# A change to a kernel

A Trainium2 kernel in raw Bass. Each change is traced through the code before it is run; then its result is given, and at the end why.

## The inputs

From the reference program:

~~~python
kernel_name = 'mk_gnn_preln_d2_gnn_r32_42a811'
~~~

The reference program's inputs, by name, type and shape:

~~~text
x: float32 [3125, 256]
src: int32 [50000]
dst: int32 [50000]
edge_attr_64: float32 [50000, 64]
edge_type_64: int32 [50000]
L0_gnn_W1: float32 [320, 256]
L0_gnn_b1: float32 [256]
L0_gnn_W2: float32 [256, 256]
L0_gnn_b2: float32 [256]
L0_gnn_Wg: float32 [320, 256]
L0_gnn_bg: float32 [256]
L0_gnn_gamma: float32 [256]
L0_gnn_beta: float32 [256]
L1_gnn_query_emb: float32 [256]
L1_gnn_Wq: float32 [256, 256]
L1_gnn_bq: float32 [256]
L1_gnn_Wk: float32 [256, 256]
L1_gnn_bk: float32 [256]
L1_gnn_Wv: float32 [256, 256]
L1_gnn_bv: float32 [256]
L1_gnn_rel_w: float32 [64, 64]
L1_gnn_Wo: float32 [256, 256]
L1_gnn_bo: float32 [256]
L1_gnn_gamma: float32 [256]
L1_gnn_beta: float32 [256]
~~~

## The kernel

This version passes the check below. Parts that the changes do not touch are left out, as marked.

~~~python
import concourse.bass as bass
from concourse import mybir
from contextlib import ExitStack
NODES, EDGES, HID, EDGE_DIM, RELS, HEADS = 3125, 50000, 256, 64, 64, 4
P = 128
HEAD = HID // HEADS
CHUNK = 256
CHUNKS = -(-EDGES // CHUNK)
WINDOWS = -(-NODES // P)
WPAD = WINDOWS + WINDOWS % 2
BLOCKS = CHUNKS + WINDOWS - 1
HALF_C = CHUNKS // 2
# ... lines 13 to 15 left out
BIG = 1e30
EPS = 1e-5
SLOTS = 4
EARLY = 13
SHARES = 64
# ... lines 21 to 36 stand in the diff
    ds = bass.ds
    edge_in_tab = nc.dram_tensor("edge_in_tab", (WPAD * P, 2 * HID), f32, kind="Internal").ap()
    kv_tab = nc.dram_tensor("kv_tab", (WPAD * P, KVW), f32, kind="Internal").ap()
    row_tab = nc.dram_tensor("row_tab", (BLOCKS, 2, 2 * CHUNK), bf16, kind="Internal").ap()
    step_tab = nc.dram_tensor("step_tab", (BLOCKS, HEADS, CHUNK + 1), f32, kind="Internal").ap()
    rows_tab = nc.dram_tensor("rows_tab", (2, P, WPAD * HID), f32, kind="Internal").ap()
    ctx = ExitStack()
    with ctx:
        def sem(name):
            return ctx.enter_context(nc.semaphore(name))
        def sems(name, n):
            return [sem(f"{name}{i}") for i in range(n)]
        def sb(where, name, shape, dt):
            return where.enter_context(nc.sbuf_tensor(name, shape, dt))
# ... lines 51 to 53 left out
        iota_node = sb(ctx, "iota_node", [P, P], f32)
        iota_part = sb(ctx, "iota_part", [P, 1], f32)
        eps_col = sb(ctx, "eps_col", [P, 1], f32)
        one_col = sb(ctx, "one_col", [P, 1], f32)
# ... lines 58 to 63 left out
        rel_col = sb(ctx, "rel_col", [P, BLOCKS, 2], f32)
        slot_i = sb(ctx, "slot_i", [1, BLOCKS], i32)
# ... lines 66 to 69 left out
        ht_hi = sb(ctx, "ht_hi", [P, 2, 2, P], f32r)
        ht_lo = sb(ctx, "ht_lo", [P, 2, 2, P], f32r)
# ... lines 72 to 74 left out
        l0 = ExitStack()
        with l0:
            gath = sb(l0, "gath", [P, SLOTS, 2, 2 * HID], f32)
            w_edge_hi = sb(l0, "w_edge_hi", [P, 2 * HID], f32r)
            w_edge_lo = sb(l0, "w_edge_lo", [P, 2 * HID], f32r)
            w2_hi = sb(l0, "w2_hi", [P, 2, HID], f32r)
            w2_lo = sb(l0, "w2_lo", [P, 2, HID], f32r)
            b2_parts = sb(l0, "b2_parts", [2 * SHARES, HID], f32r)
            ea_in = sb(l0, "ea_in", [P, SLOTS, CHUNK], f32)
            ea_parts = sb(l0, "ea_parts", [P, SLOTS, CHUNK], f32r)
            relu_hi = sb(l0, "relu_hi", [P, 2, 2 * CHUNK], f32r)
            relu_lo = sb(l0, "relu_lo", [P, 2, 2 * CHUNK], f32r)
            gate = sb(l0, "gate", [P, 2, 2 * HID], f32)
            gate_in = sb(l0, "gate_in", [P, 2, 2 * HID], f32)
            msg_hi = sb(l0, "msg_hi", [P, 2, 2, HID], f32r)
# ... lines 90 to 95 stand in the diff
            jump = sb(l0, "jump", [HALF_C, 2], f32)
            first_b = sb(l0, "first_b", [HALF_C, 2], f32)
            last_b = sb(l0, "last_b", [HALF_C, 2], f32)
            src_chunk = sb(l0, "src_chunk", [P, CHUNKS, 2], i32)
            ones_c = sb(l0, "ones_c", [P, CHUNK], f32)
            win_f = sb(l0, "win_f", [1, BLOCKS], f32)
            neg_off = sb(l0, "neg_off", [1, BLOCKS], f32)
            pro = ExitStack()
            with pro:
                dst_row = sb(pro, "dst_row", [HALF_B, 2, CHUNK], f32)
                far_row = sb(pro, "far_row", [HALF_B, 2, CHUNK], f32)
                step_row = sb(pro, "step_row", [HALF_B, 2, CHUNK + 1], f32)
# ... lines 108 to 122 left out
            msg = sb(l0, "msg", [P, MSGS, 2 * HID], f32)
        l1 = ExitStack()
        with l1:
# ... lines 126 to 141 left out
            with qt:
                q_tab = sb(qt, "q_tab", [P, WINDOWS, 2, HID], f32r)
                a0 = ExitStack()
                with a0:
                    wqkv_hi = sb(a0, "wqkv_hi", [P, 2, 3 * HID], f32r)
                    wqkv_lo = sb(a0, "wqkv_lo", [P, 2, 3 * HID], f32r)
                    b_qkv_sb = sb(a0, "b_qkv_sb", [P, 3 * HID], f32)
                    qkv_row = sb(a0, "qkv_row", [P, 2, KVW + HID], f32)
# ... lines 150 to 155 stand in the diff
                    s_row = sb(a1, "s_row", [P, CHUNK], f32)
                    carry = sb(a1, "carry", [HEADS, 2, BATCH], f32)
                    carry_col = sb(a1, "carry_col", [P, 2], f32)
                    top = sb(a1, "top", [HEADS, 2], f32)
                    factor = sb(a1, "factor", [P, HEADS], f32)
                    weight_col = sb(a1, "weight_col", [P, 2, 2, ROWS], f32)
                    weighted = sb(a1, "weighted", [P, 2, 2, VALW], f32)
                    hot1 = sb(a1, "hot1", [P, 2, 2, P], f32)
# ... lines 164 to 180 left out
        def kept(slot, first, n):
            if slot < KEEP - 12:
                return kept_more[:, slot, :].rearrange("p (i f) -> p i f", i=2)[:, :, first:first + n]
            at = slot - (KEEP - 12)
# ... lines 185 to 191 stand in the diff
        pool_step, consts, act_consts = sem("pool_step"), sem("consts"), sem("act_consts")
        d_step, a_step = sem("d_step"), sem("a_step")
        counted, cumulated, sel_ready, rows_ready, off_ready, cols_ready, meta_ready = (
            sem(n) for n in ("counted", "cumulated", "sel_ready", "rows_ready", "off_ready", "cols_ready", "meta_ready"))
        w_hi_done, w_lo_done, wqkv_hi_done, wqkv_lo_done, bo_hi_done, bo_lo_done = (
            sem(n) for n in ("w_hi_done", "w_lo_done", "wqkv_hi_done", "wqkv_lo_done", "bo_hi_done", "bo_lo_done"))
        var_done, std_done, norm_done = sem("var_done"), sem("std_done"), sem("norm_done")
        h_done, ht_ready, ht_hi_done, ht_lo_done, proj_ready, row_ready = (
            sem(n) for n in ("h_done", "ht_ready", "ht_hi_done", "ht_lo_done", "proj_ready", "row_ready"))
        row_stored = sems("row_stored", 2)
        gath_in, ea_arrived = sems("gath_in", SLOTS), sems("ea_arrived", SLOTS)
        idx_done, ea_hi_done, ea_lo_done, z_ready, relu_hi_done, relu_lo_done, gate_done, core_ready = (
            sem(n) for n in ("idx_done", "ea_hi_done", "ea_lo_done", "z_ready", "relu_hi_done", "relu_lo_done",
                             "gate_done", "core_ready"))
# ... lines 206 to 211 stand in the diff
            sem(n) for n in ("h2_done", "ht2_ready", "ht2_hi_done", "ht2_lo_done", "qkv_ready", "qkv_done",
                             "q_hi_done", "q_lo_done"))
        kv_stored = sems("kv_stored", 2)
        brow_in, kept_in = sems("brow_in", BROWS), sems("kept_in", BATCH)
        idx1_done, hot_t_done, key_ready, key_copied, query_fetched, query_ready, prod_done, scores_ready = (
            sem(n) for n in ("idx1_done", "hot_t_done", "key_ready", "key_copied", "query_fetched", "query_ready",
                             "prod_done", "scores_ready"))
        far_done, steps_known, steps_out, steps_arrived = sem("far_done"), sem("steps_known"), sem("steps_out"), sems("steps_arrived", 2)
        scores_copied, local_done, ends_done, ends_ready, ran, carried, topped, shrunk, carry_done, carry_ready = (
            sem(n) for n in ("scores_copied", "local_done", "ends_done", "ends_ready", "ran", "carried", "topped", "shrunk",
                             "carry_done", "carry_ready"))
        col_done, forth_done, back_done, max_done, exp_done, factor_done, expt_ready, weights_done, rescaled = (
            sem(n) for n in ("col_done", "forth_done", "back_done", "max_done", "exp_done", "factor_done", "expt_ready",
                             "weights_done", "rescaled"))
        weighted_done, hot1_done, agg_ready, agg_added = (
            sem(n) for n in ("weighted_done", "hot1_done", "agg_ready", "agg_added"))
        rows_saved, rows_back = sems("rows_saved", 2), sem("rows_back")
        v_arrived, y_stored = sems("v_arrived", 2), sem("y_stored")
        ow_in, inv_done, mean_done, mix_done, mt_ready, mt_hi_done, mt_lo_done, o_ready, o_done = (
            sem(n) for n in ("ow_in", "inv_done", "mean_done", "mix_done", "mt_ready", "mt_hi_done", "mt_lo_done",
                             "o_ready", "o_done"))
        x2_normed, x2_scaled, x2_scaled_early, y_early_done, y_late_done = (
            sem(n) for n in ("x2_normed", "x2_scaled", "x2_scaled_early", "y_early_done", "y_late_done"))
        idx_seen, rel_in, rel_done, agg_zero = sem("idx_seen"), sem("rel_in"), sem("rel_done"), sem("agg_zero")
        segments_known = sem("segments_known")
        def after(engine, signal, n):
            if not isinstance(n, int) or n > 0:
                engine.wait_ge(signal, n)
        def pipeline(engine, stages, count, body, straight=False):
            rounds = count // body
            def step(k, u):
                for stage, lag in stages:
                    if isinstance(k, int) and not 0 <= body * k + u - lag < count:
                        continue
                    stage(k + (u - lag) // body, (u - lag) % body)
            peeled = -(-max(lag for _, lag in stages) // body) + 1
            for k in range(peeled):
                for u in range(body):
                    step(k, u)
            if straight:
                for k in range(peeled, rounds):
                    for u in range(body):
                        step(k, u)
            else:
                with engine.Fori(peeled, rounds) as k:
                    for u in range(body):
                        step(k, u)
# ... lines 259 to 277 stand in the diff
        block = ctx.enter_context(nc.Block())
        @block.sync
        def _(sp):
            for kind, array in enumerate((src, dst, etype)):
                sp.dma_start(nat_i[:, kind, :, :], array[0:CHUNKS, :].rearrange("(g p) e -> p g e", g=2)).then_inc(nat_in, 16)
            with nc.allow_non_contiguous_dma(reason="one number a chunk"):
                sp.dma_start(ends_i[:, 2, :], dst[1:CHUNKS + 1, 0:1].rearrange("(g p) o -> p (g o)", g=2)).then_inc(nat_in, 16)
# ... lines 285 to 288 left out
            for half in range(2):
                rows = slice(half * EDGE_DIM, (half + 1) * EDGE_DIM)
                sp.dma_start(w_edge[rows, 0:HID], w1[HID:HID + EDGE_DIM, :]).then_inc(w_in, 16)
                sp.dma_start(w_edge[rows, HID:], wg[HID:HID + EDGE_DIM, :]).then_inc(w_in, 16)
# ... lines 293 to 302 left out
            for r in range(2):
                for h in range(HEADS):
                    sp.dma_start(step_tab[r * HALF_B:(r + 1) * HALF_B, h, :], step_row[:, r, :]).then_inc(steps_out, 16)
            def store_rows(k, q):
# ... lines 307 to 314 stand in the diff
                    sp.dma_start(ea_in[half * EDGE_DIM:(half + 1) * EDGE_DIM, slot, :], chunk).then_inc(ea_arrived[slot], 16)
            chunks_and_blocks(sp, [(load_edges, 0, CHUNKS)])
            sp.wait_ge(sum_added, BLOCKS)
            sp.dma_start(wqkv_sb, wqkv.rearrange("(c p) n -> p c n", p=P)).then_inc(rel_in, 16)
# ... lines 319 to 321 left out
            def store_keys_values(k, q):
                w = 2 * k + q
                sp.wait_ge(qkv_done, w + 1)
                sp.dma_start(kv_tab[ds(w * P, P), :], qkv_row[:, q, 0:KVW]).then_inc(kv_stored[q], 16)
# ... lines 326 to 335 left out
            def load_block_row(k, q):
                b = KEEP * k + q
                slot = q % BROWS
                after(sp, hot_t_done, b - BROWS + 1)
                for half in range(2):
                    sp.dma_start(block_row[half * RELS:(half + 1) * RELS, slot, :, :].rearrange("p k e -> p (k e)"),
                                 row_tab[ds(b, 1), half, :].to_broadcast([RELS, 2 * CHUNK])).then_inc(brow_in[slot], 16)
            def load_steps(k, q):
                if q % BATCH == 0:
                    g, half = 2 * k + q // BATCH, q // BATCH
                    after(sp, max_done, g - 1)
                    sp.dma_start(steps_in[0:ROWS, half, :], step_tab[ds(KEEP * k + q, BATCH), :, :].rearrange("b h e -> (b h) e")).then_inc(steps_arrived[half], 16)
# ... lines 348 to 360 left out
            for w in range(WINDOWS):
                rows = min(P, NODES - w * P)
# ... lines 363 to 369 left out
        def _(pool):
            steps = [0]
            def step(ins):
                steps[0] += 1
                ins.then_inc(pool_step, 1)
                pool.wait_ge(pool_step, steps[0])
# ... lines 376 to 472 left out
            g.tensor_tensor(xs_back[:], xs_back[:], ln1_sb[:, 1:2, :].to_broadcast([P, WINDOWS, HID]), ALU.add).then_inc(beta1_added, 1)
            pool.wait_ge(inv_done, 1)
            for w in range(WINDOWS):
                heads = agg[:, w, :].rearrange("p (h d) -> p h d", h=HEADS)[:, :, 0:HEAD]
                g.tensor_tensor(heads, heads, inv[:, w, :].unsqueeze(2).to_broadcast([P, HEADS, HEAD]), ALU.mult).then_inc(mean_done, 1)
            pool.wait_ge(beta1_added, 1)
            for w in range(EARLY + 1):
                if w < EARLY:
                    pool.wait_ge(x2_normed, w + 1)
                    g.tensor_tensor(hs_back[:, w, :], hs_back[:, w, :], ln1_sb[:, 0, :], ALU.mult).then_inc(x2_scaled_early, 1)
                if w >= 1:
                    pool.wait_ge(x2_scaled_early, w)
                    g.tensor_tensor(hs_back[:, w - 1, :], hs_back[:, w - 1, :], xs_back[:, w - 1, :], ALU.add).then_inc(y_early_done, 1)
        @block.scalar
        def _(act):
# ... lines 488 to 491 left out
            s.copy(w_node_hi[:], w_node[:]).then_inc(w_hi_done, 1)
            s.copy(w_edge_hi[:], w_edge[:]).then_inc(w_hi_done, 1)
            s.copy(w2_hi[:], w2_sb[:]).then_inc(w_hi_done, 1)
            s.copy(b2_parts[:], b2_sb[:]).then_inc(w_hi_done, 1)
            def normed(done):
                def stage(k, q):
                    w = 2 * k + q
                    s.activation(hs[:, ds(w, 1), :].rearrange("p o f -> p (o f)"),
                                 xs[:, ds(w, 1), :].rearrange("p o f -> p (o f)"), ACT.Relu,
                                 bias=shift[:, ds(w, 1)], scale=rstd[:, ds(w, 1)]).then_inc(done, 1)
                return stage
            def high_rows(k, q):
# ... lines 504 to 506 left out
                s.copy(ht_hi[:, q, :, :], bank[q][:, 0:HID].rearrange("p (c n) -> p c n", c=2)).then_inc(ht_hi_done, 1)
            def far_rows(k, q):
                if isinstance(k, int) and k == 0 and q == 0:
                    act.wait_ge(meta_ready, 1)
                    s.mul(far_row[:].rearrange("p r e -> p (r e)"), bank[2][0:HALF_B, :], FAR_APART).then_inc(far_done, 1)
            act.wait_ge(var_done, 1)
# ... lines 513 to 552 stand in the diff
            s.activation(std[:], mean_var[:, :, 1], ACT.Sqrt, bias=eps_col[:]).then_inc(std_done, 1)
            act.wait_ge(norm_done, 2)
            def norm_messages(k, q):
                w = 2 * k + q
                rows = hs[:, ds(w, 1), :].rearrange("p o f -> p (o f)")
                s.activation(rows, rows, ACT.Identity, bias=shift[:, ds(w, 1)], scale=rstd[:, ds(w, 1)]).then_inc(n1_done, 1)
            pipeline(act, [(norm_messages, 0)], WPAD, 2, straight=True)
            act.wait_ge(var_done, 3)
            s.activation(std[:], mean_var[:, :, 1], ACT.Sqrt, bias=eps_col[:]).then_inc(std_done, 1)
# ... lines 562 to 575 left out
            def high_parts(k, q):
# ... lines 577 to 580 left out
                s.mul(q_tab[:, ds(w, 1), 0, :].rearrange("p o f -> p (o f)"), qkv_row[:, q, KVW:], 1 / HEAD ** 0.5).then_inc(q_hi_done, 1)
            pipeline(act, [(enhance, 1), (normed(h2_done), 0), (high_parts, 3)], WPAD, 2)
            def fetch_query(k, q):
# ... lines 584 to 586 left out
                s.copy(q_now[:, q % 2, :, :].rearrange("p t f -> p (t f)"),
                       q_tab[:, ds(w, 1), :, :].rearrange("p o t f -> p (o t f)")).then_inc(query_fetched, 1)
            def copy_keys(k, q):
                b = KEEP * k + q
                act.wait_ge(key_ready, b + 1)
                s.copy(kept(q, 0, CHUNK), bank[q % 2][:].rearrange("p (c e) -> p c e", c=2)).then_inc(key_copied, 1)
            def copy_scores(k, q):
                if q % BATCH == BATCH - 1:
# ... lines 595 to 597 left out
                    s.copy(s_row[:], bank[4][:, 0:CHUNK]).then_inc(scores_copied, 1)
            def exponents(k, q):
# ... lines 600 to 606 left out
            def copy_weights(k, q):
                if q % BATCH == BATCH - 1:
                    g, half = 2 * k + q // BATCH, q // BATCH
                    act.wait_ge(expt_ready, g + 1)
                    after(act, weighted_done, BATCH * (g - 1))
# ... lines 612 to 618 stand in the diff
            def deviation(n, some):
                act.wait_ge(var_done, n)
                s.activation(std[:, some], mean_var[:, some, 1], ACT.Sqrt, bias=eps_col[:]).then_inc(std_done, 1)
            def norm_output(w):
                s.activation(hs_back[:, w, :], hs_back[:, w, :], ACT.Identity, bias=shift[:, w:w + 1], scale=rstd[:, w:w + 1]).then_inc(x2_normed, 1)
            for w in range(WINDOWS):
                act.wait_ge(mt_ready, w + 1)
                after(act, o_ready, w - 1)
                s.copy(ht_hi[:, w % 2, :, :], bank[w % 2][:, 0:HID].rearrange("p (c n) -> p c n", c=2)).then_inc(mt_hi_done, 1)
# ... lines 628 to 641 left out
        def _(dve):
            v = nc.vector
            steps = [0]
            def step(ins):
                steps[0] += 1
                ins.then_inc(d_step, 1)
                dve.wait_ge(d_step, steps[0])
# ... lines 649 to 655 left out
            v.scalar_tensor_tensor(count[:], in0=ends_w[:, 1, :], scalar=1.0, in1=ends_w[:, 0, :], op0=ALU.add, op1=ALU.subtract).then_inc(counted, 1)
            v.scalar_tensor_tensor(jump[:], in0=ends_w[:, 2, :], scalar=-1.0, in1=ends_w[:, 1, :], op0=ALU.add, op1=ALU.subtract).then_inc(counted, 1)
# ... lines 658 to 674 left out
            v.tensor_tensor(w_node_lo[:], w_node[:], w_node_hi[:], ALU.subtract).then_inc(w_lo_done, 1)
            v.tensor_tensor(w_edge_lo[:], w_edge[:], w_edge_hi[:], ALU.subtract)
            v.tensor_tensor(b2_parts[SHARES:, :], b2_sb[SHARES:, :], b2_parts[SHARES:, :], ALU.subtract)
            v.tensor_tensor(w2_lo[:], w2_sb[:], w2_hi[:], ALU.subtract).then_inc(w_lo_done, 1)
# ... lines 679 to 689 left out
            def scale_and_shift(n, some=slice(0, WPAD)):
                dve.wait_ge(std_done, n)
                step(v.reciprocal(rstd[:, some], std[:, some]))
                v.scalar_tensor_tensor(shift[:, some], in0=mean_var[:, some, 0], scalar=-1.0, in1=rstd[:, some], op0=ALU.mult, op1=ALU.mult).then_inc(norm_done, 1)
# ... lines 694 to 705 left out
            v.tensor_scalar(row_b[:, :, 1, 1, :], types, float(RELS), None, ALU.add)
            v.tensor_copy(row_b[:, :, 0, 0, :], dst_row[:])
            v.tensor_copy(row_b[:, :, 1, 0, :], dst_row[:]).then_inc(meta_ready, 1)
            def low_rows(k, q):
                w = 2 * k + q
                dve.wait_ge(ht_hi_done, w + 1)
                v.tensor_tensor(ht_lo[:, q, :, :], bank[q][:, 0:HID].rearrange("p (c n) -> p c n", c=2), ht_hi[:, q, :, :],
                                ALU.subtract).then_inc(ht_lo_done, 1)
            def add_bias(k, q):
                w = 2 * k + q
                dve.wait_ge(proj_ready, w + 1)
                if not isinstance(w, int) or w >= 2:
# ... lines 718 to 758 stand in the diff
                                    (low_message, 3, BLOCKS), (add_sums, 4, BLOCKS)])
            dve.wait_ge(sum_added, BLOCKS)
            statistics(hs)
            scale_and_shift(2)
            def scale(k, q):
                w = 2 * k + q
                dve.wait_ge(n1_done, w + 1)
                rows = hs[:, ds(w, 1), :].rearrange("p o f -> p (o f)")
                v.tensor_tensor(rows, rows, ln0_sb[:, 0, :], ALU.mult).then_inc(scaled_done, 1)
# ... lines 768 to 786 left out
            def qkv_bias(k, q):
# ... lines 788 to 796 left out
                v.tensor_tensor(qkv_row[:, q, KVW:], bank[4 + q][:, 0:HID], b_qkv_sb[:, 2 * HID:], ALU.add).then_inc(qkv_done, 1)
            def low_parts(k, q):
                w = 2 * k + q
                if isinstance(w, int) and w >= WINDOWS:
                    return
                dve.wait_ge(q_hi_done, w + 1)
                hi, lo = (q_tab[:, ds(w, 1), t, :].rearrange("p o f -> p (o f)") for t in range(2))
                v.scalar_tensor_tensor(lo, in0=qkv_row[:, q, KVW:], scalar=1 / HEAD ** 0.5, in1=hi,
                                       op0=ALU.mult, op1=ALU.subtract).then_inc(q_lo_done, 1)
            dve.wait_ge(consts, 2)
            pipeline(dve, [(low_enhanced, 0), (qkv_bias, 1), (low_parts, 2)], WPAD, 2)
            def one_hot_t(k, q):
# ... lines 809 to 815 stand in the diff
                b = KEEP * k + q
                dve.wait_ge(key_copied, b + 1)
                dve.wait_ge(query_ready, b + 1)
                v.tensor_tensor(kept(q, 0, CHUNK), bank[2 + q % 2][:].rearrange("p (c e) -> p c e", c=2), kept(q, 0, CHUNK), ALU.mult).then_inc(prod_done, 1)
            def local_maxima(k, q):
# ... lines 821 to 826 left out
                v.tensor_tensor_scan(m_row[0:ROWS, 0, :], steps_in[0:ROWS, half, 0:CHUNK], s_row[0:ROWS, :], -BIG, ALU.add, ALU.max)
                v.tensor_tensor_scan(m_row[0:ROWS, 1, ::-1], steps_in[0:ROWS, half, CHUNK:0:-1], s_row[0:ROWS, ::-1], -BIG, ALU.add, ALU.max).then_inc(local_done, 1)
# ... lines 829 to 833 left out
            def running_maxima(k, q):
# ... lines 835 to 842 left out
                v.tensor_tensor_scan(run_max[:, half, 1, BATCH - 1::-1], through[:, 1, ds(first, BATCH)], bank[5][0:HEADS, 2 * BATCH - 1:BATCH - 1:-1],
                                     -BIG, ALU.add, ALU.max).then_inc(ran, 1)
# ... lines 845 to 856 left out
                v.tensor_scalar(top[:, 1:2], run_max[:, half, 0, 0:1], top[:, 0:1], follows[:, ds(first, 1)], ALU.subtract, ALU.mult).then_inc(shrunk, 1)
                dve.wait_ge(shrunk, g + 1)
                v.tensor_scalar(shrink[0:HEADS, :], ident[0:HEADS, 0:HEADS], top[:, 1:2], None, ALU.mult).then_inc(carry_done, 1)
            def segment_maxima(k, q):
# ... lines 861 to 868 left out
                v.tensor_tensor_scan(m_row[0:ROWS, 1, ::-1], steps_in[0:ROWS, half, CHUNK:0:-1], m_row[0:ROWS, 0, ::-1], carry_col[0:ROWS, 1:2], ALU.add, ALU.max).then_inc(back_done, 1)
                dve.wait_ge(back_done, g + 1)
                v.tensor_tensor(m_row[0:ROWS, 0, :], s_row[0:ROWS, :], m_row[0:ROWS, 1, :], ALU.subtract).then_inc(max_done, 1)
            def weight_values(k, q):
                b = KEEP * k + q
                half, turn = q // BATCH, q % BATCH
                dve.wait_ge(weights_done, 2 * k + half + 1)
                after(dve, agg_ready, b - 1)
                v.tensor_tensor(weighted[:, q % 2, :, :].rearrange("p i (h d) -> p i h d", h=HEADS),
                                kept(q, HID, VALW).rearrange("p i (h d) -> p i h d", h=HEADS),
                                weight_col[:, half, :, HEADS * turn:HEADS * (turn + 1)].unsqueeze(3).to_broadcast([P, 2, HEADS, HEADW]),
                                ALU.mult).then_inc(weighted_done, 1)
            def one_hot1(k, q):
# ... lines 882 to 886 left out
            def rescale(k, q):
# ... lines 888 to 893 left out
                rows = agg[:, ds(w, 1), :].rearrange("p o (h d) -> p (o h) d", h=HEADS)
                v.tensor_tensor(rows, rows, factor[:].unsqueeze(2).to_broadcast([P, HEADS, HEADW]), ALU.mult).then_inc(rescaled, 1)
            def add_agg(k, q):
# ... lines 897 to 903 left out
                rows = agg[:, ds(w, 1), :].rearrange("p o f -> p (o f)")
                v.tensor_tensor(rows, rows, bank[6 + q % 2][:, 0:VALW], ALU.add).then_inc(agg_added, 1)
            node_phase_over(dve)
            dve.wait_ge(consts, 2)
            v.tensor_reduce(out=head_of[:, 0:HEADS], in_=ident[:].rearrange("p (j h) -> p h j", h=HEADS), axis=AX.X, op=ALU.add)
            v.tensor_reduce(out=turn_of[:], in_=ident[:, 0:ROWS].rearrange("p (j h) -> p j h", h=HEADS), axis=AX.X, op=ALU.add).then_inc(consts, 1)
# ... lines 910 to 916 stand in the diff
            step(v.tensor_scalar(empty[:], sums, 0.0, None, ALU.is_equal))
            step(v.tensor_tensor(denom[:], sums, empty[:], ALU.add))
            v.reciprocal(inv[:], denom[:]).then_inc(inv_done, 1)
            dve.wait_ge(bo_hi_done, 2)
            v.tensor_tensor(b_o_parts[SHARES:, :], b_o_sb[SHARES:, :], b_o_parts[SHARES:, :], ALU.subtract)
            v.tensor_tensor(wo_lo[:], wo_sb[:], wo_hi[:], ALU.subtract).then_inc(bo_lo_done, 1)
            def mix(w):
# ... lines 924 to 927 left out
                v.scalar_tensor_tensor(heads(mixed[:, w % 2, :]), in0=heads(v_in[:, w % 2, :]), scalar=empty[:, w, 0:1], in1=heads(agg[:, w, :]),
                                       op0=ALU.mult, op1=ALU.add).then_inc(mix_done, 1)
            def low_mixed(w):
                dve.wait_ge(mt_hi_done, w + 1)
                v.tensor_tensor(ht_lo[:, w % 2, :, :], bank[w % 2][:, 0:HID].rearrange("p (c n) -> p c n", c=2),
                                ht_hi[:, w % 2, :, :], ALU.subtract).then_inc(mt_lo_done, 1)
            def add_h(w):
                dve.wait_ge(o_ready, w + 1)
                v.tensor_tensor(hs_back[:, w, :], hs_back[:, w, :], bank[2 + w % 2][:, 0:HID], ALU.add).then_inc(o_done, 1)
# ... lines 937 to 951 left out
            for w in range(EARLY, WINDOWS + 1):
                if w < WINDOWS:
                    dve.wait_ge(x2_normed, w + 1)
                    v.tensor_tensor(hs_back[:, w, :], hs_back[:, w, :], ln1_sb[:, 0, :], ALU.mult).then_inc(x2_scaled, 1)
                if w > EARLY:
                    dve.wait_ge(x2_scaled, w - EARLY)
                    v.tensor_tensor(hs_back[:, w - 1, :], hs_back[:, w - 1, :], xs_back[:, w - 1, :], ALU.add).then_inc(y_late_done, 1)
        @block.tensor
        def _(pe):
            def mm(out_, lhs, rhs, start, stop):
                return nc.tensor.matmul(out_, lhsT=lhs, rhs=rhs, start=start, stop=stop)
# ... lines 963 to 1005 left out
            def transpose_rows(rows, source_done, freed, ready):
                def stage(k, q):
                    w = 2 * k + q
                    pe.wait_ge(source_done, w + 1)
                    after(pe, freed, w - 1)
                    for c in range(2):
                        last = tr(bank[q][:, c * P:(c + 1) * P], rows[:, w, c * P:(c + 1) * P], c == 0, c == 1)
                    last.then_inc(ready, 1)
                return stage
            def three_products(to, q, hi, lo, cols, stop=True):
                for c in range(2):
                    mm(to, ht_hi[:, q, c, :], hi[:, c, cols], c == 0, False)
                    mm(to, ht_hi[:, q, c, :], lo[:, c, cols], False, False)
                    last = mm(to, ht_lo[:, q, c, :], hi[:, c, cols], False, stop and c == 1)
# ... lines 1020 to 1022 left out
                pe.wait_ge(ht_lo_done, w + 1)
                after(pe, row_ready, w - 1)
                three_products(bank[4 + q][:], q, w_node_hi, w_node_lo, slice(0, 2 * HID)).then_inc(proj_ready, 1)
            pe.wait_ge(w_lo_done, 2)
            pipeline(pe, [(transpose_rows(hs, h_done, ht_lo_done, ht_ready), 0), (project_nodes, 1)], WPAD, 2, straight=True)
# ... lines 1028 to 1068 stand in the diff
            pe.wait_ge(rel_in, 4 * 16)
            def project_qkv(k, q):
                w = 2 * k + q
                pe.wait_ge(ht2_lo_done, w + 1)
                after(pe, qkv_done, w - 1)
# ... lines 1074 to 1076 left out
            pipeline(pe, [(transpose_rows(hs, h2_done, ht2_lo_done, ht2_ready), 0), (project_qkv, 1)], WPAD, 2, straight=True)
# ... lines 1078 to 1080 left out
            def keys_and_queries(k, q):
# ... lines 1082 to 1085 left out
                for c in range(2):
                    to = bank[q % 2][:, c * CHUNK:(c + 1) * CHUNK]
# ... lines 1088 to 1093 left out
                for c in range(2):
                    to = bank[2 + q % 2][:, c * CHUNK:(c + 1) * CHUNK]
                    for t in range(2):
                        last = mm(to, q_now[:, q % 2, t, c * P:(c + 1) * P], hot_t(q)[:, 0, :], t == 0, t == 1)
                last.then_inc(query_ready, 1)
            def add_heads(k, q):
                b = KEEP * k + q
                g, turn = 2 * k + q // BATCH, q % BATCH
# ... lines 1102 to 1110 left out
            def ends_of_rows(k, q):
                if q % BATCH == BATCH - 1:
# ... lines 1113 to 1115 left out
                    mm(bank[5][:, 0:2 * BATCH], head_of[:], row_ends[:].rearrange("p i j -> p (i j)"), True, True).then_inc(ends_ready, 1)
            def carry_to_rows(k, q):
                if q % BATCH == BATCH - 1:
# ... lines 1119 to 1121 left out
                    mm(bank[5][:, 40:40 + HEADS], first_hot[:], shrink[:], True, True).then_inc(carry_ready, 1)
            def weights_to_columns(k, q):
# ... lines 1124 to 1130 left out
            def aggregate(k, q):
                b = KEEP * k + q
                pe.wait_ge(hot1_done, b + 1)
                pe.wait_ge(weighted_done, b + 1)
                after(pe, agg_added, b - 1)
                for i in range(2):
# ... lines 1137 to 1143 stand in the diff
            for w in range(WINDOWS + 2):
                if w < WINDOWS:
                    q = w % 2
                    pe.wait_ge(mix_done, w + 1)
                    after(pe, mt_lo_done, w - 1)
# ... lines 1149 to 1151 left out
                if w >= 2:
# ... lines 1153 to 1155 left out
                    to = bank[2 + q][:, 0:HID]
                    three_products(to, q, wo_hi, wo_lo, slice(0, HID), stop=False)
                    mm(to, share[:], b_o_parts[:], False, True).then_inc(o_ready, 1)
def kernel(x, src, dst, edge_attr_64, edge_type_64, L0_gnn_W1, L0_gnn_b1, L0_gnn_W2, L0_gnn_b2, L0_gnn_Wg, L0_gnn_bg,
# ... lines 1160 to 1165 left out
    def rows(a, n, fill):
# ... lines 1167 to 1201 left out
~~~

## The check

Each version is built for the chip and then run in the instruction-level simulator with its race detector on. The run must end, and the outputs must be finite and agree with the reference within bounds. A version can fail by a data race, a semaphore race, a deadlock, NaN or inf, wrong values, a read of memory that it has not written, or a refusal by the build. The simulator fills memory that was never written with NaN and refuses most reads of bytes that still belong to an earlier tile.

## Change 1, to the kernel above

~~~diff
--- before.py
+++ after.py
@@ -21,16 +21,16 @@
 HEADW = HEAD + 1
 VALW = HEADS * HEADW
 KVW = HID + VALW
-BATCH = 11
+BATCH = 10
 BATCHES = BLOCKS // BATCH
 ROWS = BATCH * HEADS
 KEEP = 2 * BATCH
-BROWS = 2
+BROWS = 4
 MSGS = 32
 LATE = WINDOWS - 1
 FIRST_COL = HEADS * BATCH - 2
 FAR_APART = 2.0 ** 100
-assert CHUNKS % 2 == 0 and CHUNKS % (2 * SLOTS) == SLOTS and MSGS % SLOTS == 0 and MSGS > LATE + 4 and BLOCKS % KEEP == 0 and KEEP % BROWS == 0
+assert CHUNKS % (2 * SLOTS) == SLOTS and MSGS % SLOTS == 0 and MSGS > LATE + 4 and BLOCKS % KEEP == 0 and KEEP % BROWS == 0
 def build(nc, x, src, dst, etype, ea, w1, wg, b_cat, w2, b2, ln0, query_col, wqkv, b_qkv, rel, wo, b_o, ln1, out):
     f32, i32, f32r, bf16 = mybir.dt.float32, mybir.dt.int32, mybir.dt.float32r, mybir.dt.bfloat16
     ALU, ACT, AX = mybir.AluOpType, mybir.ActivationFunctionType, mybir.AxisListType
@@ -90,6 +90,7 @@
             msg_lo = sb(l0, "msg_lo", [P, 2, 2, HID], f32r)
             dist = sb(l0, "dist", [P, 2, 2, P], f32)
             hot = sb(l0, "hot", [P, 2, 2, P], f32r)
+            hot_late = sb(l0, "hot_late", [P, 2, 2, P], f32)
             ends_i = sb(l0, "ends_i", [HALF_C, 3, 2], i32)
             ends_w = sb(l0, "ends_w", [HALF_C, 3, 2], f32)
             count = sb(l0, "count", [HALF_C, 2], f32)
@@ -150,6 +151,7 @@
                 a1 = ExitStack()
                 with a1:
                     kept_more = sb(a1, "kept_more", [P, KEEP - 12, 2 * KVW], f32)
+                    hot_more = sb(a1, "hot_more", [P, 2, 2, CHUNK], f32r)
                     idx1 = sb(a1, "idx1", [P, 2, BATCH, 2], i32)
                     block_row = sb(a1, "block_row", [P, BROWS, 2, CHUNK], bf16)
                     q_now = sb(a1, "q_now", [P, 2, 2, HID], f32r)
@@ -185,7 +187,9 @@
             rows = (xs if at < 6 else hs)[:].rearrange("p w f -> p (w f)")
             return rows[:, (at % 6) * 2 * KVW:(at % 6 + 1) * 2 * KVW].rearrange("p (i f) -> p i f", i=2)[:, :, first:first + n]
         def hot_t(turn):
-            return (ht_hi if turn % 2 == 0 else ht_lo)[:].rearrange("p q c n -> p (q c n)").rearrange("p (k e) -> p k e", k=2)
+            if turn % 4 >= 2:
+                return hot_more[:, turn % 2, :, :]
+            return (ht_hi if turn % 4 == 0 else ht_lo)[:].rearrange("p q c n -> p (q c n)").rearrange("p (k e) -> p k e", k=2)
         m_row, through = ln0_sb, ends_row
         bank = [ctx.enter_context(nc.psum_tensor(f"bank{i}", [P, 512], f32)) for i in range(8)]
         nat_in, x_in, w_in, lw_in, row_out = sem("nat_in"), sem("x_in"), sem("w_in"), sem("lw_in"), sem("row_out")
@@ -206,6 +210,7 @@
         gate_ready, gate_added, msg_done, msg_hi_done, msg_lo_done, dist_done, hot_done, sum_ready, sum_added = (
             sem(n) for n in ("gate_ready", "gate_added", "msg_done", "msg_hi_done", "msg_lo_done", "dist_done", "hot_done",
                              "sum_ready", "sum_added"))
+        hot_late_done = sem("hot_late_done")
         beta_added, beta1_added, n1_done, scaled_done, x1_done = (
             sem(n) for n in ("beta_added", "beta1_added", "n1_done", "scaled_done", "x1_done"))
         h2_done, ht2_ready, ht2_hi_done, ht2_lo_done, qkv_ready, qkv_done, q_hi_done, q_lo_done = (
@@ -259,19 +264,10 @@
             for u in range(max(lag for _, lag in stages)):
                 step(rounds, u)
         def chunks_and_blocks(engine, stages):
-            def step(k, u):
+            for u in range(max(count + lag for _, lag, count in stages)):
                 for stage, lag, count in stages:
-                    if isinstance(k, int) and not 0 <= MSGS * k + u - lag < count:
-                        continue
-                    stage(k + (u - lag) // MSGS, (u - lag) % MSGS)
-            rounds = CHUNKS // MSGS
-            for u in range(MSGS):
-                step(0, u)
-            with engine.Fori(1, rounds) as k:
-                for u in range(MSGS):
-                    step(k, u)
-            for u in range(max(count + lag for _, lag, count in stages) - rounds * MSGS):
-                step(rounds, u)
+                    if 0 <= u - lag < count:
+                        stage(u - lag)
         def node_phase_over(engine):
             for q in range(2):
                 engine.wait_ge(kv_stored[q], 16 * (WPAD // 2))
@@ -307,8 +303,8 @@
                 sp.wait_ge(row_ready, 2 * k + q + 1)
                 sp.dma_start(edge_in_tab[ds((2 * k + q) * P, P), :], node_row[:, q, :]).then_inc(row_stored[q], 16)
             pipeline(sp, [(store_rows, 0)], WPAD, 2)
-            def load_edges(k, q):
-                c, slot = MSGS * k + q, q % SLOTS
+            def load_edges(c):
+                slot = c % SLOTS
                 after(sp, ea_lo_done, c - SLOTS + 1)
                 chunk = ea[ds(c, 1), :, :].rearrange("o d e -> (o d) e")
                 for half in range(2):
@@ -513,40 +509,35 @@
             s.activation(std[:], mean_var[:, :, 1], ACT.Sqrt, bias=eps_col[:]).then_inc(std_done, 1)
             act.wait_ge(norm_done, 1)
             pipeline(act, [(normed(h_done), 0), (far_rows, 2), (high_rows, 1)], WPAD, 2)
-            def split_edges(k, q):
-                c, slot = MSGS * k + q, q % SLOTS
-                act.wait_ge(ea_arrived[slot], 32 * ((MSGS // SLOTS) * k + q // SLOTS + 1))
+            def split_edges(c):
+                slot = c % SLOTS
+                act.wait_ge(ea_arrived[slot], 32 * (c // SLOTS + 1))
                 after(act, z_ready, c - SLOTS + 1)
                 s.copy(ea_parts[:, slot, :], ea_in[:, slot, :]).then_inc(ea_hi_done, 1)
-            def relu_inner(k, q):
-                c = MSGS * k + q
+            def relu_inner(c):
                 act.wait_ge(z_ready, c + 1)
                 after(act, core_ready, c - 1)
-                s.activation(relu_hi[:, q % 2, :], bank[q % 2][:], ACT.Relu).then_inc(relu_hi_done, 1)
-            def gates(k, q):
-                c = MSGS * k + q
+                s.activation(relu_hi[:, c % 2, :], bank[c % 2][:], ACT.Relu).then_inc(relu_hi_done, 1)
+            def gates(c):
                 act.wait_ge(gate_added, c + 1)
                 after(act, msg_done, c - 1)
-                s.activation(gate[:, q % 2, :], gate_in[:, q % 2, :], ACT.Sigmoid).then_inc(gate_done, 1)
-            def high_message(k, q):
-                b = MSGS * k + q
+                s.activation(gate[:, c % 2, :], gate_in[:, c % 2, :], ACT.Sigmoid).then_inc(gate_done, 1)
+            def high_message(b):
                 m = act.value_load(slot_i[0:1, ds(b, 1)], min_val=0, max_val=MSGS - 1)
-                act.wait_ge(msg_done, min(b, CHUNKS - 1) + 1 if isinstance(b, int) else b + 1)
+                act.wait_ge(msg_done, b + 1)
                 after(act, sum_ready, b - 1)
-                s.copy(msg_hi[:, q % 2, :, :].rearrange("p i f -> p (i f)"), msg[:, ds(m, 1), :].rearrange("p o f -> p (o f)")).then_inc(msg_hi_done, 1)
-            def distances(k, q):
-                b = MSGS * k + q
+                s.copy(msg_hi[:, b % 2, :, :].rearrange("p i f -> p (i f)"), msg[:, ds(m, 1), :].rearrange("p o f -> p (o f)")).then_inc(msg_hi_done, 1)
+            def distances(b):
                 after(act, hot_done, b - 1)
                 for i in range(2):
-                    last = s.activation(dist[:, q % 2, i, :], iota_node[:], ACT.Square, bias=rel_col[:, ds(b, 1), i], scale=-1.0)
+                    last = s.activation(dist[:, b % 2, i, :], iota_node[:], ACT.Square, bias=rel_col[:, ds(b, 1), i], scale=-1.0)
                 last.then_inc(dist_done, 1)
-            def one_hot(k, q):
-                b = MSGS * k + q
+            def one_hot(b):
                 act.wait_ge(dist_done, b + 1)
                 after(act, sum_ready, b - 1)
-                s.activation(hot[:, q % 2, :, :], dist[:, q % 2, :, :], ACT.Relu, bias=one_col[:], scale=-1.0).then_inc(hot_done, 1)
-            chunks_and_blocks(act, [(split_edges, 0, CHUNKS), (one_hot, 4, BLOCKS), (distances, 3, BLOCKS), (relu_inner, 2, CHUNKS),
-                                    (high_message, 4, BLOCKS), (gates, 3, CHUNKS)])
+                s.activation(hot[:, b % 2, :, :], dist[:, b % 2, :, :], ACT.Relu, bias=one_col[:], scale=-1.0).then_inc(hot_done, 1)
+            chunks_and_blocks(act, [(split_edges, 0, CHUNKS), (one_hot, 4, CHUNKS), (distances, 3, CHUNKS), (relu_inner, 2, CHUNKS),
+                                    (high_message, 4, CHUNKS), (gates, 3, CHUNKS)])
             act.wait_ge(rel_in, 4 * 16)
             s.copy(wqkv_hi[:], wqkv_sb).then_inc(wqkv_hi_done, 1)
             act.wait_ge(var_done, 2)
@@ -612,7 +603,7 @@
                     s.copy(weight_col[:, half, :, :], bank[5][:, P:3 * P].rearrange("p (i r) -> p i r", i=2)[:, :, 0:ROWS]).then_inc(weights_done, 1)
             node_phase_over(act)
             act.wait_ge(q_lo_done, WINDOWS)
-            pipeline(act, [(fetch_query, 0), (copy_keys, 1), (copy_scores, 3), (copy_weights, 7), (exponents, 6)], BLOCKS, KEEP)
+            pipeline(act, [(fetch_query, 0), (copy_keys, 1), (copy_scores, 2), (copy_weights, 6), (exponents, 5)], BLOCKS, KEEP)
             act.wait_ge(ow_in, 4 * 16)
             s.copy(b_o_parts[:], b_o_sb[:]).then_inc(bo_hi_done, 1)
             s.copy(wo_hi[:], wo_sb[:]).then_inc(bo_hi_done, 1)
@@ -718,41 +709,41 @@
                     dve.wait_ge(row_stored[q], 16 * k)
                 v.tensor_tensor(node_row[:, q, :], bank[4 + q][:], b_cat_sb[:], ALU.add).then_inc(row_ready, 1)
             pipeline(dve, [(low_rows, 0), (add_bias, 1)], WPAD, 2)
-            def low_edges(k, q):
-                c, slot = MSGS * k + q, q % SLOTS
+            def low_edges(c):
+                slot = c % SLOTS
                 dve.wait_ge(ea_hi_done, c + 1)
                 rows = slice(EDGE_DIM, 2 * EDGE_DIM)
                 v.tensor_tensor(ea_parts[rows, slot, :], ea_in[rows, slot, :], ea_parts[rows, slot, :], ALU.subtract).then_inc(ea_lo_done, 1)
-            def low_relu(k, q):
-                c = MSGS * k + q
+            def low_relu(c):
                 dve.wait_ge(relu_hi_done, c + 1)
-                v.scalar_tensor_tensor(relu_lo[:, q % 2, :], in0=bank[q % 2][:], scalar=0.0, in1=relu_hi[:, q % 2, :],
+                v.scalar_tensor_tensor(relu_lo[:, c % 2, :], in0=bank[c % 2][:], scalar=0.0, in1=relu_hi[:, c % 2, :],
                                        op0=ALU.max, op1=ALU.subtract).then_inc(relu_lo_done, 1)
-            def add_gate(k, q):
-                c = MSGS * k + q
+            def add_gate(c):
                 dve.wait_ge(gate_ready, c + 1)
-                v.tensor_tensor(gate_in[:, q % 2, :].rearrange("p (i f) -> p i f", i=2),
-                                bank[2 + q % 2][:].rearrange("p (i f) -> p i f", i=2), gath[:, q % SLOTS, :, HID:],
+                v.tensor_tensor(gate_in[:, c % 2, :].rearrange("p (i f) -> p i f", i=2),
+                                bank[2 + c % 2][:].rearrange("p (i f) -> p i f", i=2), gath[:, c % SLOTS, :, HID:],
                                 ALU.add).then_inc(gate_added, 1)
-            def message(k, q):
-                c = MSGS * k + q
+            def message(c):
                 dve.wait_ge(core_ready, c + 1)
                 dve.wait_ge(gate_done, c + 1)
                 after(dve, msg_lo_done, c - MSGS + LATE + 1)
-                v.tensor_tensor(msg[:, q, :], bank[4 + q % 2][:], gate[:, q % 2, :], ALU.mult).then_inc(msg_done, 1)
-            def low_message(k, q):
-                b = MSGS * k + q
+                v.tensor_tensor(msg[:, c % MSGS, :], bank[4 + c % 2][:], gate[:, c % 2, :], ALU.mult).then_inc(msg_done, 1)
+            def low_message(b):
+                if b >= CHUNKS:
+                    for i in range(2):
+                        last = v.tensor_scalar(hot_late[:, b % 2, i, :], iota_node[:], rel_col[:, b, i:i + 1], None, ALU.is_equal)
+                    last.then_inc(hot_late_done, 1)
+                    return
                 m = dve.value_load(slot_i[0:1, ds(b, 1)], min_val=0, max_val=MSGS - 1)
                 dve.wait_ge(msg_hi_done, b + 1)
-                v.tensor_tensor(msg_lo[:, q % 2, :, :].rearrange("p i f -> p (i f)"), msg[:, ds(m, 1), :].rearrange("p o f -> p (o f)"),
-                                msg_hi[:, q % 2, :, :].rearrange("p i f -> p (i f)"), ALU.subtract).then_inc(msg_lo_done, 1)
-            def add_sums(k, q):
-                b = MSGS * k + q
+                v.tensor_tensor(msg_lo[:, b % 2, :, :].rearrange("p i f -> p (i f)"), msg[:, ds(m, 1), :].rearrange("p o f -> p (o f)"),
+                                msg_hi[:, b % 2, :, :].rearrange("p i f -> p (i f)"), ALU.subtract).then_inc(msg_lo_done, 1)
+            def add_sums(b):
                 w = dve.value_load(win_i[0:1, ds(b, 1)], min_val=0, max_val=WINDOWS - 1)
                 dve.wait_ge(sum_ready, b + 1)
                 after(dve, sum_added, b)
                 rows = hs[:, ds(w, 1), :].rearrange("p o f -> p (o f)")
-                v.tensor_tensor(rows, rows, bank[6 + q % 2][:, 0:HID], ALU.add).then_inc(sum_added, 1)
+                v.tensor_tensor(rows, rows, bank[6 + b % 2][:, 0:HID], ALU.add).then_inc(sum_added, 1)
             dve.wait_ge(steps_out, 2 * HEADS * 16)
             dve.wait_ge(row_out, 32)
             chunks_and_blocks(dve, [(message, 3, CHUNKS), (low_relu, 2, CHUNKS), (add_gate, 2, CHUNKS), (low_edges, 0, CHUNKS),
@@ -809,7 +800,7 @@
                 b = KEEP * k + q
                 slot = q % BROWS
                 dve.wait_ge(brow_in[slot], 32 * ((KEEP // BROWS) * k + q // BROWS + 1))
-                after(dve, query_ready, b - 1)
+                after(dve, query_ready, b - 3)
                 v.tensor_scalar(hot_t(q).rearrange("p k e -> p (k e)"), block_row[:, slot, :, :].rearrange("p k e -> p (k e)"),
                                 iota_part[:], None, ALU.is_equal).then_inc(hot_t_done, 1)
             def products(k, q):
@@ -910,7 +901,7 @@
             dve.wait_ge(consts, 3)
             dve.wait_ge(segments_known, 1)
             dve.wait_ge(agg_zero, 1)
-            pipeline(dve, [(one_hot_t, 0), (products, 1), (weight_values, 18), (one_hot1, 18), (rescale, 20), (add_agg, 20), (local_maxima, 3),
+            pipeline(dve, [(one_hot_t, 0), (products, 2), (weight_values, 17), (one_hot1, 17), (rescale, 19), (add_agg, 19), (local_maxima, 3),
                            (running_maxima, 4), (segment_maxima, 5)], BLOCKS, KEEP)
             dve.wait_ge(agg_added, BLOCKS)
             sums = agg[:].rearrange("p w (h d) -> p w h d", h=HEADS)[:, :, :, HEAD:].rearrange("p w h o -> p w (h o)")
@@ -1028,41 +1019,49 @@
             pe.wait_ge(row_ready, WPAD)
             pe.wait_ge(act_consts, 1)
             pe.wait_ge(far_done, 1)
-            def edge_inputs(k, q):
-                c, slot = MSGS * k + q, q % SLOTS
-                pe.wait_ge(gath_in[slot], 32 * ((MSGS // SLOTS) * k + q // SLOTS + 1))
+            def edge_inputs(c):
+                slot = c % SLOTS
+                pe.wait_ge(gath_in[slot], 32 * (c // SLOTS + 1))
                 pe.wait_ge(ea_lo_done, c + 1)
                 for m in range(2):
-                    to = bank[q % 2][:, m * CHUNK:(m + 1) * CHUNK]
+                    to = bank[c % 2][:, m * CHUNK:(m + 1) * CHUNK]
                     for i in range(2):
                         tr(to[:, i * P:(i + 1) * P], gath[:, slot, i, m * P:(m + 1) * P], i == 0, False)
                     mm(to, w_edge_hi[:, m * P:(m + 1) * P], ea_parts[:, slot, :], False, False)
                     last = mm(to, w_edge_lo[:, m * P:(m + 1) * P], ea_parts[:, slot, :], False, True)
                 last.then_inc(z_ready, 1)
                 for i in range(2):
-                    to = bank[2 + q % 2][:, i * HID:(i + 1) * HID]
+                    to = bank[2 + c % 2][:, i * HID:(i + 1) * HID]
                     mm(to, ea_parts[:, slot, i * P:(i + 1) * P], w_edge_hi[:, HID:], True, False)
                     last = mm(to, ea_parts[:, slot, i * P:(i + 1) * P], w_edge_lo[:, HID:], False, True)
                 last.then_inc(gate_ready, 1)
-            def core(k, q):
-                pe.wait_ge(relu_lo_done, MSGS * k + q + 1)
+            def core(c):
+                pe.wait_ge(relu_lo_done, c + 1)
                 for i in range(2):
-                    to = bank[4 + q % 2][:, i * HID:(i + 1) * HID]
+                    to = bank[4 + c % 2][:, i * HID:(i + 1) * HID]
                     mm(to, share[:], b2_parts[:], True, False)
                     for c in range(2):
                         tile = slice(c * CHUNK + i * P, c * CHUNK + (i + 1) * P)
-                        mm(to, relu_hi[:, q % 2, tile], w2_hi[:, c, :], False, False)
-                        mm(to, relu_hi[:, q % 2, tile], w2_lo[:, c, :], False, False)
-                        last = mm(to, relu_lo[:, q % 2, tile], w2_hi[:, c, :], False, c == 1)
+                        mm(to, relu_hi[:, c % 2, tile], w2_hi[:, c, :], False, False)
+                        mm(to, relu_hi[:, c % 2, tile], w2_lo[:, c, :], False, False)
+                        last = mm(to, relu_lo[:, c % 2, tile], w2_hi[:, c, :], False, c == 1)
                 last.then_inc(core_ready, 1)
-            def sum_messages(k, q):
-                b = MSGS * k + q
+            def sum_messages(b):
+                if b >= CHUNKS:
+                    m = pe.value_load(slot_i[0:1, b:b + 1], min_val=0, max_val=MSGS - 1)
+                    pe.wait_ge(msg_done, CHUNKS)
+                    pe.wait_ge(hot_late_done, b - CHUNKS + 1)
+                    for i in range(2):
+                        last = mm(bank[6 + b % 2][:, 0:HID], hot_late[:, b % 2, i, :],
+                                  msg[:, ds(m, 1), i * HID:(i + 1) * HID].rearrange("p o f -> p (o f)"), i == 0, i == 1)
+                    last.then_inc(sum_ready, 1)
+                    return
                 pe.wait_ge(msg_lo_done, b + 1)
                 pe.wait_ge(hot_done, b + 1)
-                to = bank[6 + q % 2][:, 0:HID]
+                to = bank[6 + b % 2][:, 0:HID]
                 for i in range(2):
-                    mm(to, hot[:, q % 2, i, :], msg_hi[:, q % 2, i, :], i == 0, False)
-                    last = mm(to, hot[:, q % 2, i, :], msg_lo[:, q % 2, i, :], False, i == 1)
+                    mm(to, hot[:, b % 2, i, :], msg_hi[:, b % 2, i, :], i == 0, False)
+                    last = mm(to, hot[:, b % 2, i, :], msg_lo[:, b % 2, i, :], False, i == 1)
                 last.then_inc(sum_ready, 1)
             chunks_and_blocks(pe, [(edge_inputs, 0, CHUNKS), (sum_messages, 3, BLOCKS), (core, 1, CHUNKS)])
             pe.wait_ge(sum_added, BLOCKS)
@@ -1137,7 +1136,7 @@
                     last = mm(bank[6 + q % 2][:, 0:VALW], hot1[:, q % 2, i, :], weighted[:, q % 2, i, :], i == 0, i == 1)
                 last.then_inc(agg_ready, 1)
             pe.wait_ge(consts, 3)
-            pipeline(pe, [(keys_and_queries, 0), (ends_of_rows, 4), (carry_to_rows, 5), (add_heads, 2), (aggregate, 19), (weights_to_columns, 6)],
+            pipeline(pe, [(keys_and_queries, 0), (ends_of_rows, 3), (carry_to_rows, 4), (add_heads, 1), (aggregate, 17), (weights_to_columns, 5)],
                      BLOCKS, KEEP)
             pe.wait_ge(agg_added, BLOCKS)
             pe.wait_ge(bo_lo_done, 1)
~~~

### Trace

1. The hunks, in order.
 - Constants: BATCH goes from 11 to 10 and BROWS from 2 to 4, and the assert loses one term.
 - New buffers: `hot_late` [P,2,2,P] f32 in l0, and `hot_more` [P,2,2,CHUNK] f32r in a1. `hot_t` now takes its buffer by turn % 4.
 - New semaphore: `hot_late_done`.
 - `chunks_and_blocks` becomes a full Python unroll that calls `stage(u - lag)`.
 - `load_edges` on SP takes `c`.
 - The ACT edge stages take `c` or `b`. `one_hot`, `distances` and `high_message` now stop at CHUNKS.
 - The ACT attention lags of `copy_scores`, `copy_weights` and `exponents` drop by one.
 - The DVE edge stages take `c` or `b`, and `low_message` gains a late branch.
 - `one_hot_t` waits on b-3, and the DVE lags change.
 - The PE edge stages take `c` or `b`, `sum_messages` gains a late branch, and the PE lags change.

2. Constants. CHUNKS = ceil(50000/256) = 196 and WINDOWS = 25, so BLOCKS = 220. KEEP = 20, ROWS = 40, BATCHES = 22 and FIRST_COL = 38. For the assert, 196 % 8 = 4 = SLOTS, 32 % 4 = 0, 32 > 28, 220 % 20 = 0 and 20 % 4 = 0. The assert holds.

3. Space. In a1, `kept_more` shrinks from 10 to 8 slots: 2·2·516·4 = 8256 bytes freed. `hot_more` costs 2·2·256·4 = 4096 and `block_row` grows by 2·2·256·2 = 2048, so a1 shrinks. In l0, `hot_late` adds 2048 bytes. The l0 total cannot be formed because allocations are left out.

4. Four-deep `hot_t`. Turns 0, 1, 2 and 3 map to ht_hi, ht_lo, hot_more[0] and hot_more[1]. Does the write for block b catch a reader of block b-4? `after(dve, query_ready, b - 3)` means blocks 0..b-4 have finished their queries, since MATMULs complete in program order. The slot is free. `load_block_row` waits `hot_t_done >= b - BROWS + 1` = b-3, so the row of block b-4 has been consumed. Both windows match depth 4.

5. The unroll and its waits. With MSGS = 32, the old `32*((MSGS//SLOTS)*k + q//SLOTS + 1)` equals `32*(c//SLOTS+1)`: c = 0 gives 32, c = 4 gives 64, c = 195 gives 1568. Parity c % 2 equals the old q % 2. The message slot c % MSGS equals the old q. Whether a left-out Pool stage also calls `chunks_and_blocks` with the old two arguments is not shown.

6. Late blocks, b = 196..219. `low_message(b)` writes `hot_late[:, b%2]` at trip b+3 on DVE, and `sum_messages(b)` waits `hot_late_done >= b-195`. Is the rewrite for b = 198 ordered after PE reads block 196? On DVE at trip 201, `low_message(198)` stands before `add_sums(197)`. The previous trip ran `add_sums(196)`, which waits `sum_ready >= 197`, so PE has finished block 196. Closed by `dve.wait_ge(sum_ready, b + 1)`. The late matmul has both operands in SBUF as f32, and `rel_col[:, b, i:i+1]` is a [P,1] scalar.

7. `core(c)` on PE. The parameter is now named `c`, and the body still contains `for c in range(2):`. Does the inner loop overwrite the chunk number? It does: Python has one local `c`. Before the change the parity came from `q`, which the inner loop never touched. Now `relu_hi[:, c % 2, tile]` inside the loop takes its parity from the inner counter.

8. core(0) by hand. `pe.wait_ge(relu_lo_done, 1)`.
 - i = 0: to = bank[4][:, 0:256]. Inner c = 0 reads relu_hi[:,0] and relu_lo[:,0], columns 0:128, which is right. Inner c = 1 reads relu_hi[:,1] and relu_lo[:,1], columns 256:384, which belong to chunk 1.
 - i = 1: c is left at 1, so to = bank[4+1][:, 256:512], the other bank.
 - For every odd or even chunk, the first HID half comes from slot 0 and the second from slot 1, and half 1 always lands in bank 5.

9. Who writes relu_hi[:,1] around core(0)? ACT `relu_inner(1)`, after `act.wait_ge(z_ready, 2)` and `after(act, core_ready, 0)`, which emits no wait. PE issues edge_inputs(1), which raises z_ready to 2, before core(0) at trip 1, so ACT may write relu_hi[:,1] while core(0) runs. PE waits only for `relu_lo_done >= 1`, which follows relu_inner(0) and not relu_inner(1). Nothing orders the ACT write and the PE read in either direction. As the Trainium skill's architecture overview puts it, engines run independently and only semaphores order them.

10. Likely timing. z_ready reaches 2 in the middle of edge_inputs(1). PE then has four gate matmuls and the first four core matmuls to run before it reads relu_hi[:,1]. ACT has split_edges(3) and distances(0) in front of relu_inner(1). The write and the read fall close together, so either may be first, and the pair is unordered in both cases.

11. relu_lo[:,1] at core(0). DVE trip 3 runs `message(0)` first, which waits `core_ready >= 1`, and only then `low_relu(1)`. So core(0) certainly reads relu_lo[:,1] before anything writes it under that name. This read stands two matmuls after the first read of relu_hi[:,1] in the same inner trip.

12. Later trips. relu_inner(2) waits `core_ready >= 1`, but core(1) still reads slot 0, so the same missing order recurs. The second half of core(2) goes to bank[5] while message(1) may still be reading it. Without the other faults, the values would be wrong too.

13. Attention lags. On DVE, `products` moves to lag 2. It reads bank[2 + q%2], which PE `keys_and_queries` fills, and the lines that free that bank are left out. These places come long after core(0).

14. Weighing. The shadowed `c` is certain. Its first symptom is the unordered pair on relu_hi[:,1] (ACT relu_inner(1) against PE core(0)). The never-written relu_lo[:,1] follows two matmuls later, with wrong values behind it. The forecast is a failure reported as a data race, with the uninitialised or NaN read as the close rival.

Verdict before the run: it fails with a data race (chance of passing: 2 in 100).

### Result

The version read memory that it had not written, or went out of bounds.

~~~text
RuntimeError: Attempt to read data for sbuf tensor relu_lo (id: 39) accessed memory that's uninitialized
~~~

## Trying a fix

Steps 7, 8 and 11 found this fault. The message's tensor `relu_lo` is the read of `relu_lo[:, 1]` by `core(0)`, when the inner `c` reaches 1 before `low_relu(1)` ran. Renaming the inner counter cures it. No other printed edge stage reuses its parameter as a counter.

~~~diff
--- before.py
+++ after.py
@@ -1041,9 +1041,9 @@
                     to = bank[4 + c % 2][:, i * HID:(i + 1) * HID]
                     mm(to, share[:], b2_parts[:], True, False)
-                    for c in range(2):
-                        tile = slice(c * CHUNK + i * P, c * CHUNK + (i + 1) * P)
-                        mm(to, relu_hi[:, c % 2, tile], w2_hi[:, c, :], False, False)
-                        mm(to, relu_hi[:, c % 2, tile], w2_lo[:, c, :], False, False)
-                        last = mm(to, relu_lo[:, c % 2, tile], w2_hi[:, c, :], False, c == 1)
+                    for m in range(2):
+                        tile = slice(m * CHUNK + i * P, m * CHUNK + (i + 1) * P)
+                        mm(to, relu_hi[:, c % 2, tile], w2_hi[:, m, :], False, False)
+                        mm(to, relu_hi[:, c % 2, tile], w2_lo[:, m, :], False, False)
+                        last = mm(to, relu_lo[:, c % 2, tile], w2_hi[:, m, :], False, m == 1)
                 last.then_inc(core_ready, 1)
             def sum_messages(b):
~~~

With `m` as the inner counter, `c` stays the chunk number, so both halves read the slot that `relu_lo_done >= c + 1` covers and land in bank 4 + c % 2, free since `message(c - 2)`. The patch adds no buffer, semaphore or wait. The remaining risk is a fault hidden behind this one: the late blocks, or the new attention lags against left-out waits. The printed order closes on both counts, so a pass is likely. Chance of passing: 82 in 100.

The patched version passed the check.

The run confirms the rename: the uninitialized read of `relu_lo` is gone and the check passes. The patched version was not run on a chip. The patch cures the fault and gives up no overlap and no part of the change; the printed lines show no other place to mend. "The printed order closes on both counts" claims too much: the attention waits are partly left out, so that part was a guess, and the lags passed only together with the rest.

## Why change 1 failed

The rule is Python's: one function has one local `c`, so a loop that rebinds a parameter changes every later use of it in that call. Before the change, the chunk's parity and the inner counter had two names, `q` and `c`, and `pe.wait_ge(relu_lo_done, ...)` covered the slot that was read.

By the code a chip would be harmed too (not run): `core(0)` would multiply leftover SBUF bytes, later chunks would mix two slots, and the `i = 1` half would always go to `bank[5]`.

The trace in hindsight. Step 14 went wrong. Step 11 had called the `relu_lo[:,1]` read certain, yet step 14 put the `relu_hi` pair first because it "follows two matmuls later". That pair is unordered, as step 9 says, but whether it is what stops the run was not certain, and a certain fault ranks above it. Step 10 also left out that PE cannot pass `pe.wait_ge(relu_lo_done, c + 1)` until `low_relu(0)` ends, which may give ACT time to reach `relu_inner(1)`.

Step 8 uses "half" in two senses: the inner `c` picks the hidden half summed over, so both `i` halves (128 edges each) mix slots 0 and 1, and it is the `i = 1` half that always lands in `bank[5]`. Step 12's `bank[5]` suspicion closes: `core(2)` waits `relu_lo_done >= 3`, and `message(1)` precedes `low_relu(2)` on DVE's FIFO. Its `relu_hi` overlap was real in the failing code. The patched version lacks it, since slot 0's earlier reader is then `core(0)`, covered by `core_ready >= 1`.

To carry over. When a parameter is renamed, look in the body for a loop or an assignment that rebinds the new name before a later use of the parameter, and run the body once with the rebound value. When ranking the faults that follow, put a read that every write of its bytes is ordered after above an unordered pair that may fall either way.
